# A change to a kernel

A Trainium2 kernel in raw Bass. Each change is traced through the code before it is run; then its result is given, and at the end why.

## The inputs

From the reference program:

~~~python
kernel_name = 'mk_seq_preln_d2_jaxref_r8_33eab3'
~~~

The reference program's inputs, by name, type and shape:

~~~text
L0_attn_X: float32 [4, 512, 256]
L0_attn_ln_g: float32 [256]
L0_attn_ln_b: float32 [256]
L0_attn_Wq: float32 [256, 256]
L0_attn_bq: float32 [256]
L0_attn_Wk: float32 [256, 256]
L0_attn_bk: float32 [256]
L0_attn_Wv: float32 [256, 256]
L0_attn_bv: float32 [256]
L0_attn_Wo: float32 [256, 256]
L0_attn_bo: float32 [256]
L0_ffn_gate_W_packed: int32 [2048, 128]
L0_ffn_gate_scales: float32 [2048, 8]
L0_ffn_up_W_packed: int32 [2048, 128]
L0_ffn_up_scales: float32 [2048, 8]
L0_ffn_down_W_packed: int32 [256, 1024]
L0_ffn_down_scales: float32 [256, 64]
L1_attn_Wq: float32 [256, 256]
L1_attn_bq: float32 [256]
L1_attn_Wk: float32 [256, 256]
L1_attn_bk: float32 [256]
L1_attn_Wv: float32 [256, 256]
L1_attn_bv: float32 [256]
L1_attn_Wo: float32 [256, 256]
L1_attn_bo: float32 [256]
L1_ffn_gate_w: float32 [64, 256]
L1_ffn_w_gate_up: float32 [64, 352, 256]
L1_ffn_w_down: float32 [64, 256, 176]
L1_ffn_ws_gate_up: float32 [704, 256]
L1_ffn_ws_down: float32 [256, 352]
~~~

## The kernel

This version passes the check below. Parts that the changes do not touch are left out, as marked.

~~~python
from contextlib import ExitStack
import numpy as np
import concourse.bass as bass
from concourse import mybir
F32 = mybir.dt.float32
F32R = mybir.dt.float32r
BF16 = mybir.dt.bfloat16
I32 = mybir.dt.int32
U32 = mybir.dt.uint32
ALU = mybir.AluOpType
ACT = mybir.ActivationFunctionType
AX_X = mybir.AxisListType.X
P = 128
D = 256
T = 2048
S = 512
B = T // S
CT = 4
CHUNK = CT * P
NCH = T // CHUNK
KD = D // P
NTT = T // P
LN_EPS = 1e-5
NEG = -1e30
class Scope:
    def __init__(self, nc, ctx, tag):
        self.nc, self.ctx, self.tag = nc, ctx, tag
    def sbuf(self, name, shape, dt=F32):
        return self.ctx.enter_context(self.nc.sbuf_tensor(f"{self.tag}_{name}", shape, dt))
    def psum(self, name, shape, dt=F32):
        return self.ctx.enter_context(self.nc.psum_tensor(f"{self.tag}_{name}", shape, dt))
    def sem(self, name):
        return self.ctx.enter_context(self.nc.semaphore(f"{self.tag}_{name}"))
def make_constants(nc, x_dram, x_sb, ident, ident_bf, mask_q):
    with ExitStack() as ctx:
        s = Scope(nc, ctx, "const")
        x_loaded, filled, shaped = s.sem("x_loaded"), s.sem("filled"), s.sem("shaped")
        block = ctx.enter_context(nc.Block())
        @block.sync
        def _(sp):
            for c in range(NCH):
                sp.dma_start(x_sb[:, c * CT:(c + 1) * CT, :],
                             x_dram[c].rearrange("(i p) d -> p i d", p=P)).then_inc(x_loaded, 16)
            sp.wait_ge(x_loaded, 16 * NCH)
        @block.gpsimd
        def _(pool):
            for t in (ident, ident_bf, mask_q):
                pool.memset(t[:, :], 0.0).then_inc(filled, 1)
            pool.wait_ge(filled, 3)
            for t in (ident, ident_bf):
                pool.affine_select(out=t[:, :], in_=t[:, :], compare_op=ALU.not_equal, fill=1.0, base=0,
                                   pattern=[[-1, P]], channel_multiplier=1).then_inc(shaped, 1)
            pool.affine_select(out=mask_q[:, :], in_=mask_q[:, :], compare_op=ALU.is_ge, fill=NEG, base=0,
                               pattern=[[-1, P]], channel_multiplier=1).then_inc(shaped, 1)
            pool.wait_ge(shaped, 3)
# ... lines 56 to 63 left out
class NormStats:
    def __init__(self, s, n=CT, tag=""):
        self.n = n
        self.stats = s.sbuf(f"stats{tag}", [P, n, 6])
        self.mv = s.sbuf(f"mv{tag}", [P, n, 2])
        self.var = s.sbuf(f"var{tag}", [P, n])
        self.inv = s.sbuf(f"inv{tag}", [P, n])
        self.root = s.sbuf(f"root{tag}", [P, n])
        self.tmp = s.sbuf(f"tmp{tag}", [P, n])
        self.rstd = s.sbuf(f"rstd{tag}", [P, n])
        self.inv_done = s.sem(f"inv_done{tag}")
        self.root_done = s.sem(f"root_done{tag}")
    def mean(self, i):
        return self.mv[:, i, 0:1]
    def on_vector(self, dve, tile, turn=0):
# ... lines 79 to 96 left out
    def on_scalar(self, act, turn=0):
# ... lines 98 to 101 left out
def project_qkv(nc, tag, x_sb, ident, w, affine, q_dram, k_dram, v_dram, heads, pitch):
    hd = D // heads
    with ExitStack() as ctx:
# ... lines 105 to 136 left out
        block = ctx.enter_context(nc.Block())
        NQ = 2 * KD
        @block.sync
        def _(sp):
# ... lines 141 to 162 left out
        def _(pool):
            pool.memset(vs[:, :, :], 0.0).then_inc(v_columns_set, 1)
            pool.wait_ge(v_columns_set, 1)
            for i in range(CT):
                pool.memset(v4[:, i, :, hd:hd + 1], 1.0).then_inc(v_columns_set, 1)
        @block.vector
        def _(dve):
# ... lines 170 to 191 left out
            def body(c, more):
# ... lines 193 to 195 left out
                for n in range(NQ):
                    j, m = n // KD, n % KD
                    dve.wait_ge(hi_done, c * NQ + n + 1)
                    dve.scalar_tensor_tensor(out=lo[:, j, m, :], in0=ps_qk[:, n, :], scalar=bqk[:, j, m:m + 1],
                                             in1=hi[:, j, m, :], op0=ALU.add, op1=ALU.subtract).then_inc(lo_done, 1)
                wait(dve, v_stored, c * 16)
                for b in range(2):
                    dve.wait_ge(v_done, c * 2 + b + 1)
                    dve.tensor_tensor(v4[:, 2 * b:2 * b + 2, :, 0:hd],
                                      ps_v[:, b, :, :].rearrange("p i (h c) -> p i h c", c=hd),
                                      bv[:, :].rearrange("p (h c) -> p h c", c=hd).unsqueeze(1)
                                      .to_broadcast([P, 2, heads, hd]), ALU.add).then_inc(v_written, 1)
# ... lines 208 to 213 left out
        def _(act):
# ... lines 215 to 238 left out
        def _(pe):
            def turn(c):
# ... lines 241 to 273 left out
class Unit:
    def __init__(self, t, c):
        self.t, self.c = t, c
        self.n = t * SLOTS + c
        self.slot = c % SLOTS
        self.turn = t + c // SLOTS
    def plus(self, d):
        return Unit(self.t, self.c + d)
    def exists(self):
        return not isinstance(self.n, int) or 0 <= self.n < UNITS
def attention(nc, tag, ident, ident_bf, mask_q, q_dram, k_dram, v_dram, att_dram,
# ... lines 285 to 289 left out
    rows = hu * pitch
    last_part = len(parts) - 1
    n_loads = sum(len(q) + len(k) for q, k in parts)
    with ExitStack() as ctx:
# ... lines 294 to 327 left out
        block = ctx.enter_context(nc.Block())
        def loop(eng, body):
            for u in range(-1, SLOTS):
                body(Unit(0, u))
            with eng.Fori(1, UNITS // SLOTS - 1) as t:
                for c in range(SLOTS):
                    body(Unit(t, c))
            for u in range(UNITS - SLOTS, UNITS + 2):
                body(Unit(0, u))
# ... lines 337 to 350 left out
        def _(sp):
# ... lines 352 to 365 left out
            def load_maxima(u):
# ... lines 367 to 369 left out
                for r in range(2):
                    sp.dma_start(qs[last_part][u.slot][NEG_ROW + r:NEG_ROW + r + 1, :, :].bitcast(F32),
                                 neg_t[r * nt:(r + 1) * nt, :]).then_inc(neg_loaded[u.slot], 16)
# ... lines 373 to 394 left out
        def set_rows(eng, stacks, is_k, z):
            stack, zeroed = stacks[last_part][z], zero_rows_set[z]
            ins = eng.memset(stack[64:P, :, :].bitcast(F32), 0.0)
            if is_k:
                ins.then_inc(zeroed, 1)
                eng.wait_ge(zeroed, 1)
# ... lines 401 to 405 left out
        def _(pool):
            set_rows(pool, qs, 0, 0)
            for z in range(1, SLOTS):
                set_rows(pool, qs, 0, z)
                set_rows(pool, ks, 1, z)
            def mask(u):
                if not u.exists():
                    return
                for n in range(nx):
                    pool.wait_ge(exp_done, u.n * nx + n + 1)
                    pool.sem_inc(exp_seen, 1)
                    diagonal = pt[:, 2 * n:2 * n + 2, 0:P]
                    pool.affine_select(out=diagonal, in_=diagonal, compare_op=ALU.is_ge, fill=0.0, base=0,
                                       pattern=[[0, 2], [1, P]], channel_multiplier=-1).then_inc(masked, 1)
            if causal:
                loop(pool, lambda u: mask(u.plus(-1)))
        @block.tensor
        def _(pe):
            def scores_q(u, step, part):
# ... lines 425 to 431 left out
                if step == 0 and part == 0:
                    pe.wait_ge(qk_loaded[z], (u.turn + 1) * 16 * n_loads)
                of_step = len(groups[step])
                for n in range((part * of_step + 1) // 2, ((part + 1) * of_step + 1) // 2):
                    g = group(step, n)
                    wait(pe, max_done, u.n * ng + g - 1)
                    bank = (u.c * ng + g) % 2
# ... lines 439 to 449 left out
            def scores_k(u, j, part):
# ... lines 451 to 453 left out
                if j == 0 and part == 0:
                    pe.wait_ge(neg_loaded[z], (u.turn + 1) * 32)
# ... lines 456 to 464 left out
            def values(u, j):
# ... lines 466 to 468 left out
                if j == 0:
                    pe.wait_ge(v_loaded[z], (u.turn + 1) * 16)
# ... lines 471 to 488 left out
            def turn_maxima(u):
# ... lines 490 to 493 left out
                pe.transpose(ps_tr[0:2 * nt, 0:P], neg[:, :, :].bitcast(F32).rearrange("p r n -> p (r n)"),
                             ident[:, :]).then_inc(neg_turned, 1)
# ... lines 496 to 516 left out
        def _(act):
# ... lines 518 to 532 left out
            def copy_maxima(u):
# ... lines 534 to 537 left out
                if w.exists():
                    act.wait_ge(neg_loaded[w.slot], (w.turn + 1) * 32)
# ... lines 540 to 551 left out
        def _(dve):
# ... lines 553 to 561 left out
            def split_maxima(u):
                if not u.exists():
                    return
                dve.drain()
                wait(dve, neg_turned, u.n)
                dve.tensor_scalar(neg[:, 0, :], mx[:, :, :].rearrange("p h i -> p (h i)"), -1.0, None, ALU.mult)
                dve.drain()
# ... lines 569 to 571 left out
                dve.drain()
            def normalize(u):
# ... lines 574 to 579 left out
                dve.drain()
                dve.tensor_tensor(att[:, :, :].rearrange("p i (h c) -> p i h c", c=hd), out[:, :, :, 0:hd],
                                  rsum[:, :, :, :].to_broadcast([P, CT, hu, hd]), ALU.mult).then_inc(normalized, 1)
# ... lines 583 to 592 left out
def project_out(nc, tag, x_sb, ident, wo, bo, att_dram, decoder=None, n_decoded=0, xn_all=None):
    with ExitStack() as ctx:
# ... lines 595 to 598 left out
        at = [s.sbuf(f"at{z}", [P, CT, D]) for z in range(2)]
        att_t = [s.sbuf(f"att_t{z}", [P, KD, CHUNK]) for z in range(2)]
        ps_t = s.psum("ps_t", [P, 2, KD, CHUNK])
        ps_y = s.psum("ps_y", [P, CT, S])
        weights_loaded = s.sem("weights_loaded")
        loaded = [s.sem(f"loaded{z}") for z in range(2)]
# ... lines 605 to 608 left out
        added = s.sem("added")
        block = ctx.enter_context(nc.Block())
        @block.sync
        def _(sp):
            def load(c):
                sp.dma_start(at[c % 2][:, :, :], att_dram[c * CHUNK:(c + 1) * CHUNK, :]
                             .rearrange("(i p) f -> p i f", p=P)).then_inc(loaded[c % 2], 16)
            load(0)
            sp.dma_start(b[:, :], bo.partition_broadcast(P)).then_inc(weights_loaded, 16)
            sp.dma_start(w[:, :, :], wo.rearrange("(k p) n -> p k n", p=P)).then_inc(weights_loaded, 16)
            load(1)
            for n in range(max(NCH - 2, n_decoded)):
                if n < n_decoded:
                    decoder.load(sp, n)
                if n < NCH - 2:
                    sp.wait_ge(turned, n + 1)
                    load(n + 2)
        @block.gpsimd
        def _(pool):
            pool.wait_ge(weights_loaded, 32)
            for i in range(NTT):
                pool.tensor_tensor(x_sb[:, i, :], x_sb[:, i, :], b[:, :], ALU.add).then_inc(biased, 1)
            for n in range(n_decoded):
                decoder.multiply(pool, n)
        @block.tensor
        def _(pe):
            def turn(c):
                pe.wait_ge(loaded[c % 2], 16 * (c // 2) + 16)
# ... lines 637 to 644 left out
            for c in range(NCH):
# ... lines 646 to 648 left out
                for i in range(CT):
                    wait(pe, added, (c - 1) * CT + i + 1)
# ... lines 651 to 655 left out
        def _(act):
            def copy(c):
                act.wait_ge(turned, c + 1)
                wait(act, made, (c - 1) * CT)
                act.activation(att_t[c % 2][:, :, :], ps_t[:, c % 2, :, :], ACT.Copy).then_inc(copied, 1)
            copy(0)
            for n in range(max(NCH, n_decoded)):
                if n + 1 < NCH:
                    copy(n + 1)
                if n < n_decoded:
                    decoder.halve(act, n)
                    decoder.convert(act, n)
                if ns and n < NCH:
                    ns.on_scalar(act, n)
        @block.vector
        def _(dve):
            if decoder:
                decoder.set_table(dve)
            for c in range(NCH):
                if c < n_decoded:
                    decoder.look_up(dve, c)
                for i in range(CT):
                    dve.wait_ge(biased, c * CT + i + 1)
                    dve.wait_ge(made, c * CT + i + 1)
                    dve.tensor_tensor(x_sb[:, c * CT + i, :], x_sb[:, c * CT + i, :], ps_y[:, i, 0:D], ALU.add)\
                        .then_inc(added, 1)
                if ns:
                    dve.drain()
                    ns.on_vector(dve, lambda i: x_sb[:, c * CT + i, :], c)
                    for i in range(CT):
                        t = c * CT + i
                        dve.tensor_scalar(xn_all[:, t, :], x_sb[:, t, :], ns.mean(i), ns.rstd[:, i:i + 1],
                                          ALU.subtract, ALU.mult)
            for n in range(NCH, n_decoded):
                decoder.look_up(dve, n)
def mlp(nc, tag, x_sb, ident, w_gate, w_up, w_down, sizes, func, xn_all=None, on_sync=None, on_gpsimd=None,
        on_vector=None, decoder=None, n_decoded=0, first=None, split=False):
    nm = len(sizes)
    starts = [sum(sizes[:m]) for m in range(nm)]
    with ExitStack() as ctx:
# ... lines 696 to 705 left out
        ps_y = s.psum("ps_y", [P, 2, S])
# ... lines 707 to 715 left out
        added = s.sem("added")
        block = ctx.enter_context(nc.Block())
# ... lines 718 to 731 left out
        def _(dve):
# ... lines 733 to 735 left out
            def norm(c):
                wait(dve, turned, c)
                for i in range(CT):
# ... lines 739 to 743 left out
                    dve.tensor_scalar(xn[:, i:i + 1, :], x_sb[:, tile, :], ns.mean(i), ns.rstd[:, i:i + 1],
                                      ALU.subtract, ALU.mult).then_inc(normed, 1)
# ... lines 746 to 750 left out
            def body(c, more):
# ... lines 752 to 770 left out
                for i in range(CT):
                    dve.wait_ge(made, c * CT + i + 1)
                    tile = x_sb[:, bass.ds(c * CT + i, 1), :]
                    dve.tensor_tensor(tile, tile, ps_y[:, i % 2, 0:D].unsqueeze(1), ALU.add).then_inc(added, 1)
# ... lines 775 to 781 left out
        def _(act):
# ... lines 783 to 806 left out
        def _(pe):
            def turn(c):
# ... lines 809 to 814 left out
            def body(c, more):
# ... lines 816 to 831 left out
                for i in range(CT):
                    wait(pe, added, c * CT + i - 1)
# ... lines 834 to 842 left out
class Decoder:
    def __init__(self, s, codes, scales, out, order):
        self.codes, self.scales, self.out, self.order = codes, scales, out, order
        self.n = len(order)
        self.code = [s.sbuf(f"code{z}", [P, PIECE], I32) for z in range(2)]
        self.scale = [s.sbuf(f"scale{z}", [P, PIECE]) for z in range(2)]
        self.half = [s.sbuf(f"half{z}", [P, PIECE]) for z in range(2)]
        self.table = s.sbuf("table", [P, 1], I32)
        self.shift = s.sbuf("shift", [P, 2, PIECE], I32)
        self.product = s.sbuf("product", [P, 2, PIECE])
        self.mag = s.sbuf("mag", [P, 2, PIECE], I32)
        self.magf = s.sbuf("magf", [P, 2, PIECE])
        self.sign = s.sbuf("sign", [P, 2, PIECE], I32)
        self.signed = [s.sbuf(f"signed{z}", [P, 2, PIECE], I32) for z in range(2)]
        self.loaded = [s.sem(f"loaded{z}") for z in range(2)]
        self.halved = s.sem("halved")
        self.read = s.sem("read")
        self.converted = s.sem("converted")
        self.multiplied = s.sem("multiplied")
        self.high_done = s.sem("high_done")
        self.low_done = s.sem("low_done")
# ... lines 864 to 870 left out
    def load(self, sp, n):
        z, (w, cols) = n % 2, self.place(n)
        wait(sp, self.read, n - 1)
        sp.dma_start(self.code[z][:, :], self.codes[w][:, cols]).then_inc(self.loaded[z], 16)
        sp.dma_start(self.scale[z][:, :], self.scales[w][:, cols].unsqueeze(1).to_broadcast([8, 16, PIECE]))\
            .then_inc(self.loaded[z], 16)
    def set_table(self, dve):
        dve.memset(self.table[:, :], TABLE)
        dve.drain()
    def look_up(self, dve, n):
# ... lines 881 to 883 left out
        dve.wait_ge(self.loaded[z], 32 * (n // 2 + 1))
# ... lines 885 to 888 left out
        dve.drain()
# ... lines 890 to 895 left out
        dve.drain()
        wait(dve, self.converted, n)
        dve.tensor_scalar(self.mag[:, :, :], self.shift[:, :, :], 15, None, ALU.bitwise_and).then_inc(self.read, 1)
    def halve(self, act, n):
        z = n % 2
        act.wait_ge(self.loaded[z], 32 * (n // 2 + 1))
# ... lines 902 to 911 left out
    def multiply(self, pool, n):
        z, (w, cols) = n % 2, self.place(n)
        if n and self.is_pair(n - 1):
            w1, cols1 = self.place(n - 1)
            done = self.pairs_before(n)
            pool.wait_ge(self.high_done, done)
            pool.tensor_tensor(self.out[w1][1][:, :, cols1], self.product[:, :, :],
                               self.out[w1][0][:, :, cols1].bitcast(F32), ALU.subtract).then_inc(self.low_done, 1)
# ... lines 920 to 922 left out
        pool.tensor_tensor(out, self.magf[:, :, :], self.signed[z][:, :, :].bitcast(F32),
                           ALU.mult).then_inc(self.multiplied, 1)
NE = 64
TOP = 6
FE = 176
FEP = FE // 2
FPAD = 96
# ... lines 930 to 939 stand in the diff
        row = s.sbuf("row", [P, NTT, 1])
        row2 = s.sbuf("row2", [P, NTT, 1])
        shifted = s.sbuf("shifted", [P, NTT, NE])
        exps = s.sbuf("exps", [P, NTT, NE])
        scores = s.sbuf("scores", [P, NTT, NE])
        idx = s.sbuf("idx", [P, NTT, 8], U32)
        idxf = s.sbuf("idxf", [P, NTT, 8], BF16)
        mask = [s.sbuf(f"mask{z}", [P, NTT, NE], BF16) for z in range(2)]
        mask_bf = s.sbuf("mask_bf", [P, NTT, NE], BF16)
        before = s.sbuf("before", [P, P], BF16)
# ... lines 950 to 952 left out
        tiles = s.sbuf("tiles", [P, NE])
# ... lines 954 to 958 left out
        owner = s.sbuf("owner", [P, 2, 1])
        owner_i = s.sbuf("owner_i", [P, 2], I32)
# ... lines 961 to 966 left out
        filled = s.sem("filled")
        shaped = s.sem("shaped")
# ... lines 969 to 978 left out
        block = ctx.enter_context(nc.Block())
        @block.sync
        def _(sp):
            sp.dma_start(gw[:, :, :], gate_w.rearrange("(p k) n -> p k n", k=KD)).then_inc(gw_loaded, 16)
            n = load_shared(sp, shared_loaded)
            sp.wait_ge(owned, 1)
            sp.dma_start(expert_dram.rearrange("(p j) -> p j", p=P), owner_i[:, :]).then_inc(owner_stored, 16)
            sp.wait_ge(owner_stored, 16)
            sp.wait_ge(shared_loaded, n)
        @block.gpsimd
        def _(pool):
            pool.memset(ones[:, :], 1.0).then_inc(filled, 1)
            pool.wait_ge(filled, 1)
            pool.affine_select(out=before[:, :], in_=ones[:, :], compare_op=ALU.is_gt, fill=0.0, base=0,
                               pattern=[[1, P]], channel_multiplier=-1).then_inc(shaped, 1)
            pool.iota(iota_e[:, :], pattern=[[1, NE]], base=0, channel_multiplier=0,
# ... lines 995 to 1000 stand in the diff
                act.wait_ge(turned, i + 1)
                if i >= 2:
                    act.wait_ge(logits_done, i - 1)
                act.activation(xt[:, i % 2, :, :], ps_t[:, i % 2, 0:KD * P].rearrange("p (k t) -> p k t", k=KD),
                               ACT.Copy).then_inc(xt_ready, 1)
            act.wait_ge(shifted_done, 1)
            act.activation(exps[:, :, :], shifted[:, :, :], ACT.Exp).then_inc(exps_done, 1)
        @block.tensor
        def _(pe):
            pe.wait_ge(gw_loaded, 16)
            def turn(i):
# ... lines 1012 to 1017 left out
            for i in range(NTT):
                if i + 1 < NTT:
                    turn(i + 1)
                pe.wait_ge(xt_ready, i + 1)
                if i >= 2:
                    pe.wait_ge(logits_copied, i - 1)
                for k in range(KD):
# ... lines 1025 to 1031 stand in the diff
                for j in range(i):
                    pe.matmul(out, ones[:, :], mask_bf[:, j, :], start=j == 0, stop=False)
                pe.matmul(out, before[:, :], mask_bf[:, i, :], start=i == 0, stop=True)
            for j in range(NTT):
                ins = pe.matmul(ps_n[:, 0:NE], ones[:, :], mask_bf[:, j, :], start=j == 0, stop=j == NTT - 1)
            ins.then_inc(placed, 1)
        @block.vector
        def _(dve):
# ... lines 1040 to 1042 left out
            dve.drain()
            full = [P, NTT, NE]
            dve.tensor_reduce(row[:, :, :], logits[:, :, :], AX_X, ALU.max)
            dve.drain()
# ... lines 1047 to 1050 left out
            dve.drain()
            dve.reciprocal(row2[:, :, :], row[:, :, :])
            dve.drain()
            dve.tensor_tensor(scores[:, :, :], exps[:, :, :], row2[:, :, :].to_broadcast(full), ALU.mult)
            dve.drain()
            for i in range(NTT):
                dve.max(top[:, i, :], scores[:, i, :])
            dve.drain()
            for i in range(NTT):
                dve.max_index(idx[:, i, :], top[:, i, :], scores[:, i, :])
            dve.tensor_reduce(row[:, :, :], top[:, :, 0:TOP], AX_X, ALU.add)
            dve.drain()
            dve.tensor_copy(idxf[:, :, :], idx[:, :, :])
# ... lines 1064 to 1075 stand in the diff
                out = mask[(k + 1) % 2] if k < TOP - 1 else mask_bf
                ins = dve.tensor_tensor(out[:, :, :], mask[k % 2][:, :, :], chosen[:, k, :, :], ALU.add)
            ins.then_inc(mask_done, 1)
            dve.wait_ge(placed, 1)
            dve.tensor_scalar(count[:, :], ps_n[:, 0:NE], float(P - 1), None, ALU.add)
            dve.drain()
            dve.tensor_scalar(tiles_i[:, :], count[:, :], P.bit_length() - 1, None, ALU.logical_shift_right)
            dve.drain()
            dve.tensor_copy(tiles[:, :], tiles_i[:, :])
            dve.drain()
            dve.tensor_copy(incl[0][:, :], tiles[:, :])
            z, d = 0, 1
            while d < NE:
                dve.drain()
# ... lines 1090 to 1092 left out
            dve.drain()
# ... lines 1094 to 1097 left out
            dve.drain()
            dve.tensor_scalar(start[:, :], incl[1 - z][:, :], float(P), None, ALU.mult)
            dve.tensor_reduce(owner[:, :, :], passed[:, :, :], AX_X, ALU.add)
            dve.drain()
            dve.tensor_scalar(owner_i[:, :], owner[:, :, 0], float(NE - 1), None, ALU.min).then_inc(owned, 1)
            half = NTT // 2
            for b in range(2):
# ... lines 1105 to 1112 stand in the diff
        self.scattered = s.sem("scattered")
    def pick(self, dve, c):
        tiles = bass.ds(c * CT, CT)
        dve.tensor_tensor(self.picked[:, :, :, :], self.chosen[:, :, tiles, :],
                          self.slot[:, tiles, :].unsqueeze(1).to_broadcast([P, TOP, CT, NE]), ALU.mult)
        dve.drain()
        dve.tensor_reduce(self.slot_f[:, :, :, :], self.picked[:, :, :, :], AX_X, ALU.add)
        dve.drain()
        dve.tensor_copy(self.slots[:, :, tiles], self.slot_f[:, :, :, 0]).then_inc(self.slots_ready, 1)
    def send(self, pool):
        for i in range(NTT):
            if i % CT == 0:
                pool.wait_ge(self.slots_ready, i // CT + 1)
# ... lines 1126 to 1156 stand in the diff
        gs = s.sbuf("gs", [P, FE])
        hid = s.sbuf("hid", [P, 2 * FPAD])
        ht = [s.sbuf(f"ht{z}", [FPAD, 2, P]) for z in range(2)]
        y = [s.sbuf(f"y{z}", [P, D]) for z in range(R)]
        ps_x = s.psum("ps_x", [P, S])
        ps_gu = s.psum("ps_gu", [P, G, S])
        ps_h = s.psum("ps_h", [P, S])
        ps_y = s.psum("ps_y", [P, G, S])
        pads_set = s.sem("pads_set")
        cells_loaded = [s.sem(f"cells_loaded{z}") for z in range(R // G)]
        x_loaded = [s.sem(f"x_loaded{z}") for z in range(R)]
# ... lines 1168 to 1171 left out
        gu_done = s.sem("gu_done")
        acted = s.sem("acted")
        gated = s.sem("gated")
        h_turned = s.sem("h_turned")
# ... lines 1176 to 1182 stand in the diff
                self.t, self.c = t, c
                self.n = t * R + c
                self.slot, self.bank = c % R, c % G
                self.turn = t + c // R
            def plus(self, d):
                return Tile(self.t, self.c + d)
            def exists(self):
                return not isinstance(self.n, int) or 0 <= self.n < NTILE
        TURNS = NTILE // R
        def loop(eng, body):
            for u in range(-2, R):
                body(Tile(0, u))
            with eng.Fori(1, TURNS - 2) as t:
                for c in range(R):
                    body(Tile(t, c))
            for u in range((TURNS - 2) * R, NTILE + 1):
                body(Tile(0, u))
        @block.sync
        def _(sp):
            def load(u, first):
# ... lines 1203 to 1209 left out
                sp.wait_ge(pads_set, z + 1) if first else sp.wait_ge(y_done, last)
                if z % G == G - 1 and next_group.exists():
                    sp.wait_ge(cells_loaded[next_group.slot // G], 16 * (next_group.turn + 1))
                sp.dma_start(wd[z][0:FEP, :, :], w2[bass.ds(e, 1)].rearrange("o (p k) d -> p (o k) d", k=2))\
                    .then_inc(wd_loaded[z], 16)
            def load_cells(u):
                sp.dma_start(cells[u.slot // G][:, :], expert_dram[bass.ds(u.n, G)].unsqueeze(0))\
                    .then_inc(cells_loaded[u.slot // G], 16)
            def step(u, first, more=True):
# ... lines 1219 to 1224 stand in the diff
            for u in range(R):
                step(Tile(0, u), True)
            with sp.Fori(1, TURNS - 1) as t:
                for c in range(R):
                    step(Tile(t, c), False)
            for u in range((TURNS - 1) * R, NTILE):
                step(Tile(0, u), False, u + R - G + 1 < NTILE)
        @block.tensor
        def _(pe):
            def turn_x(u):
                if not u.exists():
                    return
# ... lines 1237 to 1243 stand in the diff
                    return
                pe.wait_ge(wgu_loaded[u.slot], 16 * (u.turn + 1))
                pe.wait_ge(xt_ready, u.n + 1)
                if u.plus(-G).exists():
# ... lines 1248 to 1260 left out
            def down(u):
                if not u.exists():
                    return
                pe.wait_ge(wd_loaded[u.slot], 16 * (u.turn + 1))
                pe.wait_ge(ht_ready, u.n + 1)
                if u.plus(-G).exists():
                    pe.wait_ge(y_copied, u.n - G + 1)
# ... lines 1268 to 1270 left out
                ins.then_inc(y_done, 1)
# ... lines 1272 to 1279 left out
        def _(act):
            def copy_x(u):
# ... lines 1282 to 1286 left out
                act.activation(xt[:, u.bank, :, :], ps_x[:, 0:KD * P].rearrange("p (k t) -> p k t", k=KD), ACT.Copy)\
                    .then_inc(xt_ready, 1)
            def gate(u):
                if not u.exists():
                    return
# ... lines 1292 to 1317 stand in the diff
                if not u.exists():
                    return
                dve.wait_ge(acted, u.n + 1)
                wait(dve, h_turned, u.n)
                dve.tensor_tensor(hid[:, 0:FE], gs[:, :], ps_gu[:, u.bank, FE:2 * FE], ALU.mult).then_inc(gated, 1)
            def copy_h(u):
# ... lines 1324 to 1326 left out
                if u.plus(-2).exists():
                    dve.wait_ge(y_done, u.n - 1)
                dve.tensor_copy(ht[u.c % 2][:, :, :], ps_h[0:FPAD, 0:2 * P].rearrange("p (k t) -> p k t", k=2))\
                    .then_inc(ht_ready, 1)
# ... lines 1331 to 1341 stand in the diff
            for z in range(R):
# ... lines 1343 to 1413 stand in the diff
                        for n in ("gate", "up"))
# ... lines 1415 to 1429 stand in the diff
            [P] * (MLP // P), ACT.Gelu_apprx_tanh, on_sync=on_sync, on_gpsimd=on_gpsimd,
            decoder=decoder, n_decoded=beside_projection, first=lambda m: 2 * (m * P // PIECE + 1), split=True)
def program(nc, a, y):
    with ExitStack() as ctx:
        s = Scope(nc, ctx, "all")
        x_sb = s.sbuf("x", [P, NTT, D])
        ident = s.sbuf("ident", [P, P])
        ident_bf = s.sbuf("ident_bf", [P, P], BF16)
        mask_q = s.sbuf("mask_q", [P, P], BF16)
        q_dram = nc.dram_tensor("q_parts", [2, D, T], F32, kind="Internal").ap()
# ... lines 1440 to 1446 stand in the diff
            affine = (a["L0_attn_ln_g"], a["L0_attn_ln_b"]) if layer == 0 else None
            v_dram = nc.dram_tensor(f"v{layer}", [T, heads * pitch], F32, kind="Internal").ap()
            scale = (D // heads) ** -0.5 if layer == 0 else SCALE_1
            project_qkv(nc, f"qkv{layer}", x_sb, ident, w, affine, q_dram, k_dram, v_dram, heads, pitch)
# ... lines 1451 to 1463 stand in the diff
def kernel(**inputs):
    import concourse.bacc as bacc
    from concourse.bass_utils import run_bass_kernel_spmd
    inp = {n: np.asarray(v) for n, v in inputs.items()}
# ... lines 1468 to 1476 left out
    gs, us, ds = (inp[f"L0_ffn_{n}_scales"] for n in ("gate", "up", "down"))
# ... lines 1478 to 1495 left out
~~~

## The check

Each version is built for the chip and then run in the instruction-level simulator with its race detector on. The run must end, and the outputs must be finite and agree with the reference within bounds. A version can fail by a data race, a semaphore race, a deadlock, NaN or inf, wrong values, a read of memory that it has not written, or a refusal by the build. The simulator fills memory that was never written with NaN and refuses most reads of bytes that still belong to an earlier tile.

## Change 1, to the kernel above

~~~diff
--- before.py
+++ after.py
@@ -930,10 +930,18 @@
 NTILE = (T * TOP - NE) // P + NE
 NSLOT = NTILE * P
 TOP_EPS = 1e-20
-def route(nc, tag, ident, gate_w, xn_all, weights, chosen, slot, expert_dram, load_shared):
+ROW_W = D
+ROW_ID = D + TOP
+ROW_AT = D + 2 * TOP
+ROW = D + 16
+SUMS = 3
+SUM_ROWS = T + P
+def route(nc, tag, ident, gate_w, rows, chosen, slot, expert_dram, load_shared):
+    xn_all = rows[:, :, 0:D]
     with ExitStack() as ctx:
         s = Scope(nc, ctx, tag)
         gw = s.sbuf("gw", [P, KD, NE])
+        token = s.sbuf("token", [P, NTT], I32)
         xt = s.sbuf("xt", [P, 2, KD, P])
         logits = s.sbuf("logits", [P, NTT, NE])
         top = s.sbuf("top", [P, NTT, 8])
@@ -995,6 +1003,7 @@
                       allow_small_or_imprecise_dtypes=True).then_inc(shaped, 1)
             pool.iota(iota_t[:, :], pattern=[[1, 2]], base=0, channel_multiplier=2,
                       allow_small_or_imprecise_dtypes=True).then_inc(shaped, 1)
+            pool.iota(token[:, :], pattern=[[P, NTT]], base=0, channel_multiplier=1).then_inc(shaped, 1)
         @block.scalar
         def _(act):
             for i in range(NTT):
@@ -1025,7 +1034,7 @@
                     ins = pe.matmul(ps_l[:, i % 2, 0:NE], xt[:, i % 2, k, :], gw[:, k, :],
                                     start=k == 0, stop=k == KD - 1)
                 ins.then_inc(logits_done, 1)
-            pe.wait_ge(shaped, 3)
+            pe.wait_ge(shaped, 4)
             pe.wait_ge(mask_done, 1)
             for i in range(NTT):
                 out = ps_pos[:, i // (NTT // 2), i % (NTT // 2), :]
@@ -1064,12 +1073,15 @@
             dve.tensor_scalar(row2[:, :, :], row[:, :, :], TOP_EPS, None, ALU.add)
             dve.drain()
             dve.reciprocal(row[:, :, :], row2[:, :, :])
-            dve.wait_ge(shaped, 3)
+            dve.wait_ge(shaped, 4)
             for k in range(TOP):
                 dve.tensor_tensor(chosen[:, k, :, :], iota_e[:, :].unsqueeze(1).to_broadcast(full),
                                   idxf[:, :, k:k + 1].to_broadcast(full), ALU.is_equal)
             dve.drain()
-            dve.tensor_tensor(weights[:, :, :], top[:, :, 0:TOP], row[:, :, :].to_broadcast([P, NTT, TOP]), ALU.mult)
+            dve.tensor_tensor(rows[:, :, ROW_W:ROW_W + TOP], top[:, :, 0:TOP],
+                              row[:, :, :].to_broadcast([P, NTT, TOP]), ALU.mult)
+            dve.tensor_copy(rows[:, :, ROW_ID:ROW_ID + TOP], idx[:, :, 0:TOP])
+            dve.tensor_copy(rows[:, :, ROW_AT:ROW_AT + 1].bitcast(I32), token[:, :].unsqueeze(2))
             dve.tensor_tensor(mask[0][:, :, :], chosen[:, 0, :, :], chosen[:, 1, :, :], ALU.add)
             for k in range(2, TOP):
                 dve.drain()
@@ -1105,8 +1117,8 @@
                 dve.tensor_tensor(slot[:, b * half:(b + 1) * half, :], ps_pos[:, b, :, :],
                                   start[:, :].unsqueeze(1).to_broadcast([P, half, NE]), ALU.add)
 class Scatter:
-    def __init__(self, s, xn_all, chosen, slot, slots, sorted_dram):
-        self.xn_all, self.chosen, self.slot, self.slots, self.dram = xn_all, chosen, slot, slots, sorted_dram
+    def __init__(self, s, rows, chosen, slot, slots, sorted_dram):
+        self.rows, self.chosen, self.slot, self.slots, self.dram = rows, chosen, slot, slots, sorted_dram
         self.picked = s.sbuf("picked", [P, TOP, CT, NE])
         self.slot_f = s.sbuf("slot_f", [P, TOP, CT, 1])
         self.slots_ready = s.sem("slots_ready")
@@ -1126,31 +1138,51 @@
             for k in range(TOP):
                 pool.indirect_dma_start(out=self.dram[:, :],
                                         out_offset=bass.IndirectOffsetOnAxis(ap=self.slots[:, k, i:i + 1], axis=0),
-                                        in_=self.xn_all[:, i, :], in_offset=None).then_inc(self.scattered, 16)
+                                        in_=self.rows[:, i, :], in_offset=None).then_inc(self.scattered, 16)
         pool.wait_ge(self.scattered, 16 * TOP * NTT)
-ZERO = 1024
-class ZeroFill:
-    def __init__(self, s, dram):
-        self.zero = s.sbuf("zero", [P, ZERO])
-        self.zero_set, self.zeroed = s.sem("zero_set"), s.sem("zeroed")
-        self.flat = dram.rearrange("(p r) d -> p (r d)", p=P)
+FILL = 3
+class EmptySlots:
+    def __init__(self, s, sorted_dram, sums):
+        self.empty = s.sbuf("empty", [P, FILL, ROW])
+        self.spare = s.sbuf("spare", [P, 1], I32)
+        self.spare_set, self.zero_set, self.row_set = s.sem("spare_set"), s.sem("zero_set"), s.sem("row_set")
+        self.filled = s.sem("filled")
+        self.slots = sorted_dram.rearrange("(r p) d -> p r d", p=P)
+        self.sums = [a.rearrange("(r p) d -> p r d", p=P) for a in sums]
     def set(self, pool):
-        pool.memset(self.zero[:, :], 0.0).then_inc(self.zero_set, 1)
+        pool.memset(self.empty[:, :, :], 0.0).then_inc(self.zero_set, 1)
+        pool.iota(self.spare[:, :], pattern=[[0, 1]], base=T, channel_multiplier=1).then_inc(self.spare_set, 1)
     def store(self, sp):
+        n = 0
         sp.wait_ge(self.zero_set, 1)
-        size = self.flat.shape[1]
-        starts = range(0, size, ZERO)
-        for a in starts:
-            n = min(ZERO, size - a)
-            sp.dma_start(self.flat[:, a:a + n], self.zero[:, 0:n]).then_inc(self.zeroed, 16)
-        sp.wait_ge(self.zeroed, 16 * len(starts))
-def experts(nc, tag, ident, w1, w2, expert_dram, sorted_dram, out_dram):
+        for a in self.sums:
+            rows = a.shape[1]
+            for r in range(0, rows, FILL):
+                m = min(FILL, rows - r)
+                sp.dma_start(a[:, r:r + m, :], self.empty[:, 0:m, 0:D]).then_inc(self.filled, 16)
+                n += 1
+        sp.wait_ge(self.filled, 16 * n)
+        sp.wait_ge(self.spare_set, 1)
+        for r in range(FILL):
+            sp.dma_start(self.empty[:, r, ROW_AT:ROW_AT + 1].bitcast(I32), self.spare[:, :]).then_inc(self.row_set, 16)
+        sp.wait_ge(self.row_set, 16 * FILL)
+        for r in range(0, NTILE, FILL):
+            m = min(FILL, NTILE - r)
+            sp.dma_start(self.slots[:, r:r + m, :], self.empty[:, 0:m, :]).then_inc(self.filled, 16)
+            n += 1
+        sp.wait_ge(self.filled, 16 * n)
+def experts(nc, tag, ident, w1, w2, expert_dram, sorted_dram, sums):
     R = 6
     G = 3
     with ExitStack() as ctx:
         s = Scope(nc, ctx, tag)
         cells = [s.sbuf(f"cells{z}", [1, G], I32) for z in range(R // G)]
-        x = [s.sbuf(f"x{z}", [P, D]) for z in range(R)]
+        x = [s.sbuf(f"x{z}", [P, ROW]) for z in range(R)]
+        owner_i = s.sbuf("owner_i", [P, NTILE], I32)
+        owner = s.sbuf("owner", [P, NTILE])
+        picked = s.sbuf("picked", [P, TOP])
+        share = [s.sbuf(f"share{z}", [P, 1]) for z in range(R)]
+        at = [s.sbuf(f"at{z}", [P, 1], U32) for z in range(R)]
         wgu = [s.sbuf(f"wgu{z}", [P, KD, 2 * FE]) for z in range(R)]
         wd = [s.sbuf(f"wd{z}", [FPAD, 2, D]) for z in range(R)]
         xt = s.sbuf("xt", [P, G, KD, P])
@@ -1176,7 +1208,9 @@
         ht_ready = s.sem("ht_ready")
         y_done = s.sem("y_done")
         y_copied = s.sem("y_copied")
-        y_stored = [s.sem(f"y_stored{z}") for z in range(R)]
+        y_added = [s.sem(f"y_added{z}") for z in range(R)]
+        owner_loaded = s.sem("owner_loaded")
+        shared_out = s.sem("shared_out")
         block = ctx.enter_context(nc.Block())
         class Tile:
             def __init__(self, t, c):
@@ -1219,6 +1253,7 @@
                 load(u, first)
                 if u.slot % G == G - 1 and more:
                     load_cells(u.plus(R - G + 1))
+            sp.dma_start(owner_i[:, :], expert_dram[0:NTILE].partition_broadcast(P)).then_inc(owner_loaded, 16)
             for u in range(0, R, G):
                 load_cells(Tile(0, u))
             sp.wait_ge(cells_loaded[0], 16)
@@ -1237,7 +1272,7 @@
                 wait(pe, xt_ready, u.n)
                 pe.wait_ge(x_loaded[u.slot], 16 * (u.turn + 1))
                 for k in range(KD):
-                    ins = pe.transpose(ps_x[:, k * P:(k + 1) * P], x[u.slot][:, k::KD], ident[:, :])
+                    ins = pe.transpose(ps_x[:, k * P:(k + 1) * P], x[u.slot][:, k:D:KD], ident[:, :])
                 ins.then_inc(x_turned, 1)
             def gate_up(u):
                 if not u.exists():
@@ -1292,26 +1327,19 @@
                 act.wait_ge(gu_done, u.n + 1)
                 wait(act, gated, u.n)
                 act.activation(gs[:, :], ps_gu[:, u.bank, 0:FE], ACT.Silu).then_inc(acted, 1)
-            def store(u):
-                if not u.exists():
-                    return
-                act.wait_ge(y_copied, u.n + 1)
-                act.dma_start(out_dram[bass.ds(u.n * P, P), :], y[u.slot][:, :]).then_inc(y_stored[u.slot], 16)
             def load_x(u):
-                if u.exists():
-                    act.dma_start(x[u.slot][:, :], sorted_dram[bass.ds(u.n * P, P), :]).then_inc(x_loaded[u.slot], 16)
+                if not u.exists():
+                    return
+                if u.plus(-R).exists():
+                    act.wait_ge(shared_out, u.n - R + 1)
+                act.dma_start(x[u.slot][:, :], sorted_dram[bass.ds(u.n * P, P), :]).then_inc(x_loaded[u.slot], 16)
             for u in range(R):
                 load_x(Tile(0, u))
             def body(u):
                 copy_x(u.plus(2))
                 gate(u.plus(1))
-                if u.plus(2).exists():
-                    load_x(u.plus(2 + R))
-                store(u.plus(-2))
+                load_x(u.plus(2 + R))
             loop(act, body)
-            store(Tile(0, NTILE - 1))
-            for z in range(R):
-                act.wait_ge(y_stored[z], 16 * ((NTILE - 1 - z) // R + 1))
         @block.vector
         def _(dve):
             def mul(u):
@@ -1331,11 +1359,23 @@
             def copy_y(u):
                 if not u.exists():
                     return
+                dve.wait_ge(y_done, u.n + 1)
+                dve.tensor_scalar(y[u.slot][:, :], ps_y[:, u.bank, 0:D], share[u.slot][:, 0:1], None, ALU.mult)\
+                    .then_inc(y_copied, 1)
+            def take_share(u):
+                if not u.exists():
+                    return
                 if u.plus(-R).exists():
-                    dve.wait_ge(y_stored[u.slot], 16 * u.turn)
-                dve.wait_ge(y_done, u.n + 1)
-                dve.tensor_copy(y[u.slot][:, :], ps_y[:, u.bank, 0:D]).then_inc(y_copied, 1)
+                    dve.wait_ge(y_added[u.slot], 16 * u.turn)
+                dve.wait_ge(x_loaded[u.slot], 16 * (u.turn + 1))
+                dve.tensor_copy(at[u.slot][:, :], x[u.slot][:, ROW_AT:ROW_AT + 1].bitcast(U32))
+                dve.scalar_tensor_tensor(out=picked[:, :], in0=x[u.slot][:, ROW_ID:ROW_ID + TOP],
+                                         scalar=owner[:, bass.ds(u.n, 1)], in1=x[u.slot][:, ROW_W:ROW_W + TOP],
+                                         op0=ALU.is_equal, op1=ALU.mult, accum_out=share[u.slot][:, :])\
+                    .then_inc(shared_out, 1)
+                dve.drain()
             def body(u):
+                take_share(u.plus(2))
                 copy_h(u)
                 mul(u.plus(1))
                 copy_y(u.plus(-1))
@@ -1343,71 +1383,82 @@
                 dve.memset(wd[z][64:FPAD, :, :], 0.0).then_inc(pads_set, 1)
             dve.memset(hid[:, FE:2 * FPAD], 0.0).then_inc(pads_set, 1)
             dve.wait_ge(pads_set, R + 1)
+            dve.wait_ge(owner_loaded, 16)
+            dve.tensor_copy(owner[:, :], owner_i[:, :])
+            dve.drain()
             loop(dve, body)
-def gather_add(nc, tag, x_sb, weights, slots, out_dram, y_dram):
-    R = 6
+        @block.gpsimd
+        def _(pool):
+            def add(u):
+                if not u.exists():
+                    return
+                before = u.plus(-SUMS)
+                if before.exists():
+                    pool.wait_ge(y_added[before.slot], 16 * (before.turn + 1))
+                pool.wait_ge(y_copied, u.n + 1)
+                pool.indirect_dma_start(out=sums[u.c % SUMS][:, :],
+                                        out_offset=bass.IndirectOffsetOnAxis(ap=at[u.slot][:, 0:1], axis=0),
+                                        in_=y[u.slot][:, :], in_offset=None, compute_op=ALU.add)\
+                    .then_inc(y_added[u.slot], 16)
+            loop(pool, lambda u: add(u.plus(-1)))
+            for z in range(R):
+                pool.wait_ge(y_added[z], 16 * ((NTILE - 1 - z) // R + 1))
+def add_sums(nc, tag, x_sb, sums, y_dram):
     with ExitStack() as ctx:
         s = Scope(nc, ctx, tag)
-        got = [s.sbuf(f"got{z}", [P, D]) for z in range(R)]
-        gathered = [s.sem(f"gathered{z}") for z in range(R)]
+        got = [[s.sbuf(f"got{c}_{k}", [P, CT, D]) for k in range(SUMS)] for c in range(NCH)]
+        loaded = [[s.sem(f"loaded{c}_{k}") for k in range(SUMS)] for c in range(NCH)]
         added = s.sem("added")
         stored = s.sem("stored")
         block = ctx.enter_context(nc.Block())
-        @block.gpsimd
-        def _(pool):
-            for i in range(NTT):
-                for k in range(TOP):
-                    n = i * TOP + k
-                    if n >= R:
-                        pool.wait_ge(added, n - R + 1)
-                    pool.indirect_dma_start(out=got[n % R][:, :], out_offset=None, in_=out_dram[:, :],
-                                            in_offset=bass.IndirectOffsetOnAxis(ap=slots[:, k, i:i + 1], axis=0))\
-                        .then_inc(gathered[n % R], 16)
+        @block.scalar
+        def _(act):
+            for c in range(NCH):
+                for k in range(SUMS):
+                    act.dma_start(got[c][k][:, :, :], sums[k][c * CHUNK:(c + 1) * CHUNK, :]
+                                  .rearrange("(i p) d -> p i d", p=P)).then_inc(loaded[c][k], 16)
         @block.vector
         def _(dve):
-            for i in range(NTT):
-                for k in range(TOP):
-                    n = i * TOP + k
-                    dve.wait_ge(gathered[n % R], 16 * (n // R + 1))
-                    if n:
-                        dve.wait_ge(added, n)
-                    dve.scalar_tensor_tensor(out=x_sb[:, i, :], in0=got[n % R][:, :], scalar=weights[:, i, k:k + 1],
-                                             in1=x_sb[:, i, :], op0=ALU.mult, op1=ALU.add).then_inc(added, 1)
+            for c in range(NCH):
+                for k in range(SUMS):
+                    dve.wait_ge(loaded[c][k], 16)
+                    if k:
+                        dve.wait_ge(added, c * SUMS + k)
+                    tiles = x_sb[:, c * CT:(c + 1) * CT, :]
+                    dve.tensor_tensor(tiles, tiles, got[c][k][:, :, :], ALU.add).then_inc(added, 1)
         @block.sync
         def _(sp):
             for c in range(NCH):
-                sp.wait_ge(added, (c + 1) * CT * TOP)
+                sp.wait_ge(added, (c + 1) * SUMS)
                 sp.dma_start(y_dram[c].rearrange("(i p) d -> p i d", p=P), x_sb[:, c * CT:(c + 1) * CT, :])\
                     .then_inc(stored, 16)
             sp.wait_ge(stored, 16 * NCH)
-def moe(nc, ctx, x_sb, xn_all, ident, gate_w, w1, w2, ws_gate_up, ws_down, sorted_dram, y_dram):
+def moe(nc, ctx, x_sb, rows, ident, gate_w, w1, w2, ws_gate_up, ws_down, sorted_dram, sums, y_dram):
     FS = ws_down.shape[0]
     sizes = [P, P, FS - 2 * P]
     s = Scope(nc, ctx, "moe")
-    weights = s.sbuf("weights", [P, NTT, TOP])
     slots = s.sbuf("slots", [P, TOP, NTT], U32)
     sgu = s.sbuf("sgu", [P, KD, 2 * FS])
     sd = s.sbuf("sd", [P, len(sizes), D])
     chosen = s.sbuf("chosen", [P, TOP, NTT, NE], BF16)
     slot = s.sbuf("slot", [P, NTT, NE])
-    scatter = Scatter(s, xn_all, chosen, slot, slots, sorted_dram)
+    scatter = Scatter(s, rows, chosen, slot, slots, sorted_dram)
     expert_dram = nc.dram_tensor("tile_expert", [2 * P], I32, kind="Internal").ap()
-    out_dram = nc.dram_tensor("y_sorted", [NSLOT, D], F32, kind="Internal").ap()
     def load_shared(sp, loaded):
         sp.dma_start(sgu[:, :, :], ws_gate_up.rearrange("(p k) f -> p k f", k=KD)).then_inc(loaded, 16)
         for m, r in enumerate(sizes):
             sp.dma_start(sd[0:r, m, :], ws_down[m * P:m * P + r, :]).then_inc(loaded, 16)
         return 16 * (1 + len(sizes))
-    route(nc, "route", ident, gate_w, xn_all, weights, chosen, slot, expert_dram, load_shared)
+    route(nc, "route", ident, gate_w, rows, chosen, slot, expert_dram, load_shared)
     mlp(nc, "shared", x_sb, ident, sgu[:, :, 0:FS], sgu[:, :, FS:2 * FS], lambda m: sd[0:sizes[m], m, :],
         sizes, ACT.Silu,
-        xn_all=xn_all, on_gpsimd=scatter.send, on_vector=scatter.pick)
-    experts(nc, "experts", ident, w1, w2, expert_dram, sorted_dram, out_dram)
-    gather_add(nc, "combine", x_sb, weights, slots, out_dram, y_dram)
+        xn_all=rows[:, :, 0:D], on_gpsimd=scatter.send, on_vector=scatter.pick)
+    experts(nc, "experts", ident, w1, w2, expert_dram, sorted_dram, sums)
+    add_sums(nc, "combine", x_sb, sums, y_dram)
 MLP = 2048
 BLOCK = 32
 SCALE_1 = 0.5
-def decoded_mlp(nc, x_sb, ident, wo, bo, att_dram, codes, scales, sorted_dram):
+def decoded_mlp(nc, x_sb, ident, wo, bo, att_dram, codes, scales, sorted_dram, sums):
     with ExitStack() as ctx:
         s = Scope(nc, ctx, "mlp_w")
         w_gate, w_up = (tuple(s.sbuf(n + part, [P, KD, MLP], F32R) for part in ("_high", "_low"))
@@ -1415,15 +1466,15 @@
         w_down = s.sbuf("down", [P, KD, MLP])
         order = [(w, n) for n in range(MLP // PIECE) for w in (0, 1)] + [(2, n) for n in range(MLP // PIECE)]
         decoder = Decoder(s, codes, scales, [w_gate, w_up, w_down], order)
-        zeros = ZeroFill(s, sorted_dram)
+        slots = EmptySlots(s, sorted_dram, sums)
         beside_projection = 4
         project_out(nc, "out0", x_sb, ident, wo, bo, att_dram, decoder, beside_projection)
         def on_sync(sp):
             for n in range(beside_projection, decoder.n):
                 decoder.load(sp, n)
-            zeros.store(sp)
+            slots.store(sp)
         def on_gpsimd(pool):
-            zeros.set(pool)
+            slots.set(pool)
             for n in range(beside_projection, decoder.n):
                 decoder.multiply(pool, n)
         mlp(nc, "mlp", x_sb, ident, w_gate, w_up, lambda m: w_down[:, m % 2, m // 2 * D:(m // 2 + 1) * D],
@@ -1440,7 +1491,8 @@
         k_dram = nc.dram_tensor("k_parts", [2, D, T], F32, kind="Internal").ap()
         att_dram = nc.dram_tensor("att", [T, D], F32, kind="Internal").ap()
         first_sem = nc.free_semaphores[0]
-        sorted_dram = nc.dram_tensor("x_sorted", [NSLOT, D], F32, kind="Internal").ap()
+        sorted_dram = nc.dram_tensor("x_sorted", [NSLOT, ROW], F32, kind="Internal").ap()
+        sums = [nc.dram_tensor(f"y_sum{k}", [SUM_ROWS, D], F32, kind="Internal").ap() for k in range(SUMS)]
         make_constants(nc, a["L0_attn_X"], x_sb, ident, ident_bf, mask_q)
         for layer, heads, pitch, causal, parts in ((0, 16, 32, True, PARTS_16), (1, 4, 66, False, PARTS_64)):
             w = {n: a[f"L{layer}_attn_{n}"] for n in ("Wq", "bq", "Wk", "bk", "Wv", "bv", "Wo", "bo")}
@@ -1451,13 +1503,14 @@
             attention(nc, f"att{layer}", ident, ident_bf, mask_q, q_dram, k_dram, v_dram, att_dram,
                       heads, pitch, causal, parts, scale)
             if layer == 1:
-                xn_all = s.sbuf("xn_all", [P, NTT, D])
-                project_out(nc, "out1", x_sb, ident, w["Wo"], w["bo"], att_dram, xn_all=xn_all)
+                rows = s.sbuf("rows", [P, NTT, ROW])
+                project_out(nc, "out1", x_sb, ident, w["Wo"], w["bo"], att_dram, xn_all=rows[:, :, 0:D])
             else:
-                decoded_mlp(nc, x_sb, ident, w["Wo"], w["bo"], att_dram, a["codes"], a["scales"], sorted_dram)
+                decoded_mlp(nc, x_sb, ident, w["Wo"], w["bo"], att_dram, a["codes"], a["scales"], sorted_dram,
+                            sums)
                 nc.all_engine_barrier(sems_to_clear=range(first_sem, nc.free_semaphores[0]))
-        moe(nc, ctx, x_sb, xn_all, ident, a["L1_ffn_gate_w"], a["L1_ffn_w_gate_up"], a["L1_ffn_w_down"],
-            a["L1_ffn_ws_gate_up"], a["L1_ffn_ws_down"], sorted_dram, y)
+        moe(nc, ctx, x_sb, rows, ident, a["L1_ffn_gate_w"], a["L1_ffn_w_gate_up"], a["L1_ffn_w_down"],
+            a["L1_ffn_ws_gate_up"], a["L1_ffn_ws_down"], sorted_dram, sums, y)
 def by_parity(m):
     r = m.shape[0]
     return m.reshape(r, MLP // D, P, 2).transpose(0, 1, 3, 2).reshape(r, MLP)
~~~

### Trace

1. Hunks in order.
- Constants: ROW_W=256, ROW_ID=262, ROW_AT=268, ROW=272, SUMS=3, SUM_ROWS=2176. `route` takes `rows`, and `xn_all` becomes a slice of it.
- `route`: new `token` iota; `shaped` waits go from 3 to 4; DVE writes weights, ids and token into `rows`.
- `Scatter`: sends 272-column rows.
- `EmptySlots` replaces `ZeroFill`: buffers `empty` and `spare`, four semaphores; fills `sums` and `sorted_dram`.
- `experts`: `x` widened; `owner`, `picked`, `share`, `at` added; `y_added` replaces `y_stored`; ACT loses its stores; DVE gains `take_share`; Pool gains accumulating scatters.
- `add_sums` replaces `gather_add`; `moe`, `decoded_mlp` and `program` are rewired.

2. Does `shaped` reach 4? In `route`, Pool increments it at `before`, `iota_e`, `iota_t` and the new `token`: four. PE and DVE both wait for 4, so DVE sees `token` before copying it. Closed by `pool.iota(token[:, :], ...).then_inc(shaped, 1)`.

3. Are the new `rows` columns right? `row` is written by `reciprocal`, the `chosen` ops follow, then `dve.drain()`, then the weights write. `idx` lies behind several drains. The id copy is U32 to F32; the token copy is integer to integer below 2^24, which fp32 internals keep exact. Token p of tile i is 128·i+p, the layout in which `x_sb` was loaded ("(i p) d -> p i d"). `add_sums` reads with the same layout. Indices agree.

4. Which columns of `rows` have no writer? 0:256 come from `project_out`, 256:262, 262:268 and 268:269 from `route`. Columns 269, 270 and 271 have none, yet `in_=self.rows[:, i, :]` sends them. Are those bytes NaN or read later? `rows` is created in layer 1, after the long layer-0 phases have used and released scoped SBUF. If addresses are handed out by scope, it starts just after `x`, `ident`, `ident_bf`, `mask_q`, where `mlp_w`'s 16 KiB high and low weights stood earlier, and those were written in full. The printed lines do not fix the address, so this is a residual risk. Downstream, the consumers of `x` name `k:D:KD`, `ROW_AT:ROW_AT + 1`, `ROW_ID:ROW_ID + TOP` and `ROW_W:ROW_W + TOP`; none touches 269 to 271. No value can reach an output from there.

5. `EmptySlots`. Sums have 2176/128=17 row groups; with FILL=3 that is 6 DMAs each, 18 in all. NTILE=(12288-64)//128+64=159, so 53 slot DMAs. SP waits 16·18=288 before overwriting `empty`'s index column, then `row_set` at 48, then 16·71=1136. Each `wait` counts all issued DMAs. Row r·128+p gets spare index 2048+p, at most 2175, inside SUM_ROWS. `empty` is [P,3,272], 3264 bytes against the old 4096. The later scatter in layer 1 is separated by `nc.all_engine_barrier`.

6. Are destination indices unique within one accumulating DMA? The Trainium skill's DMA page says a repeated index loses addends. A 128-row tile belongs to one expert, a token chooses an expert at most once, and empty rows in it hold distinct 2048+p. Unique.

7. Can two accumulating DMAs overlap on one sum? The same page says an accumulate's bytes are not held, so a semaphore wait is needed. Pool at tile n waits for tile n-3 by `pool.wait_ge(y_added[before.slot], 16 * (before.turn + 1))`. Tile 3: slot 0, 16. Tile 6: before 3, slot 3, 16. In the loop at t=2, c=0, the unit is Tile(2,-1), n=11, slot 5, turn 1; before is n=8, slot 2, turn 1, value 32, which is right. `u.c % SUMS` for c=-1 is 2, and 11%3=2. Same sum, serialized.

8. Coverage. TURNS=26; the head is u=-2..5, the loop 6..143 if `Fori`'s end is exclusive, the tail 144..159. Pool's add(u-1) covers 0..4, 5..142, 143..158. take_share(u+2) covers 0..7, 8..145, 146..158. ACT loads 0..5 first, then u+8: 6..13, 14..151, 152..158. Final Pool waits are (158-z)//6+1 per slot: 27 for z=0..2, 26 for 3..5. Matches 159.

9. Reuse of `x`. Load of n must follow PE's transpose and DVE's reads of n-6. ACT calls `copy_x(u.plus(2))` before `load_x(u.plus(2 + R))`, the same slot; copy_x's wait is left out, but it reads the transposed `ps_x`. The DVE side is `act.wait_ge(shared_out, u.n - R + 1)`. The `at` copy precedes the signalling instruction on DVE, which is a strict FIFO in the Trainium skill's PSUM page; the increment sits on the later engine instruction, so the earlier read precedes it. Covered.

10. Reuse of `y`, `at`, `share`. take_share(n) waits `y_added[u.slot]` at 16·turn before rewriting `at` and `share`, and copy_y(n) comes later on DVE, so `y` is protected too. For n=6 that is 16, tile 0 added. `dve.drain()` after the accumulator output guards `share` before `copy_y`. Pool waits `y_copied` u.n+1, behind that drain, before it uses `at` and `y`.

11. Cycle? ACT at u=0 loads 8, needing shared_out 3: DVE take_share(2), at DVE iteration 0. DVE iteration -1 needs mul(0), hence ACT gate(0), at ACT iteration -1. In general ACT iteration u needs DVE iteration u-1 finished, whose copy_y(u-2) and mul(u) rest on ACT steps through u-1. take_share(u+2) needs tile u-4 added, copied by DVE at iteration u-3. `owner_loaded` comes from SP's first DMA. PE's ordering is partly left out, but the printed dependencies go backwards only. No loop.

12. Values. `is_equal` of ids against `owner`, times weights, summed into `share`, is the weight of that expert. Empty rows give id 0, weight 0, share 0. `owner` is cast from I32 and drained. Scaling y by share, then summing three sums into `x_sb`, equals the old combine with another order of addition.

13. Operand legality. `scalar=owner[:, bass.ds(u.n, 1)]` is a register-offset [P,1] SBUF pointer scalar; the Trainium skill permits [P,1] pointers but does not say whether the offset may sit in a register. PSUM is used as one input in copy_y. Pool touches only SBUF and DRAM. The accumulating scatter is issued from Pool as the skill requires.

14. `add_sums`: 12 buffers of 4 KiB, each with its own semaphore; k=1 of chunk 0 waits `added` 1, and SP stores at 3, 6, 9, 12. Removed waits on `y_stored` went with the removed stores.

15. Weighing. Residual risks are the dynamic pointer scalar and the three unwritten columns of step 4; neither is shown to fail. The riskiest new access is the read-modify-write on `sums`, closed by the `before` wait on `y_added`. Forecast: a pass.

Verdict before the run: it passes the check (chance of passing: 75 in 100).

### Result

The version read memory that it had not written, or went out of bounds.

~~~text
RuntimeError: Attempt to read data for sbuf tensor all_rows (id: 139) accessed memory that's potentially conflicting with
  - att1_qs0_0 (line 29, 
~~~

## Trying a fix

Step 4 found columns 269 to 271 without a writer. `all_rows` is `rows`; line 29 is `Scope.sbuf`, where the released `att1_qs0_0` was allocated. `in_=self.rows[:, i, :]` reads all 272 columns, so those three need a write in `route`, before `send`.

~~~diff
--- before.py
+++ after.py
@@ -1083,4 +1083,5 @@
             dve.tensor_copy(rows[:, :, ROW_ID:ROW_ID + TOP], idx[:, :, 0:TOP])
             dve.tensor_copy(rows[:, :, ROW_AT:ROW_AT + 1].bitcast(I32), token[:, :].unsqueeze(2))
+            dve.memset(rows[:, :, ROW_AT + 1:ROW], 0.0)
             dve.tensor_tensor(mask[0][:, :, :], chosen[:, 0, :, :], chosen[:, 1, :, :], ALU.add)
             for k in range(2, TOP):
~~~

With 269:272 set, every column of `rows` has a writer before the scatter: 0:256, 256:262, 262:268, 268:269 and 269:272. The memset overlaps no other access in `route` and takes no buffer or semaphore, and it stands beside writes that reach Pool the same way. The first fault stopped the run early, so the accumulating scatters, the [P,1] scalar at a register offset and the final sums are still untried; they carry the remaining risk. Chance of passing: 82 in 100.

The patched version passed the check.

The pass confirms that columns 269 to 271 were the only fault that this check reports. The new memset removes the refused read: every column the scatter sends is defined, at the price of one more DVE instruction, with no wait added and no part of the change given up. No printed compute instruction uses the three columns after the transfer, so the patch changes only padding, not a result. The patched version was not run on a chip. The message itself gives line 29 for `att1_qs0_0`; the line of `attention` that allocates it through `Scope.sbuf` is left out.

## Why change 1 failed

The rule that decides the case is the simulator's, given in the check: most reads are refused where the bytes still belong to an earlier tile, this DMA's among them, whether or not anything uses the value. A DMA reads the full width of its `in_=`. Before the change `xn_all` was `[P, NTT, D]`, and normalization in `project_out` wrote all D columns that the scatter sent.

On a chip (not run) only the checker's rule is offended: the F32 words would be copied to `sorted_dram` and `x`, whose printed readers stop at `ROW_AT`.

The trace in hindsight. Step 4 found the three columns and the reading line, then dismissed them: "No value can reach an output from there." That answers whether results change, while the check also refuses the read itself.

The step also guessed that the bytes lay where the weights of `mlp_w` had stood, as though full earlier writes made the read safe. An earlier owner is precisely what is refused, and the code shows `rows` created after `attention` of layer 1 has closed its scope.

Step 15 repeated the mistake by listing the gap as "neither is shown to fail". The register-offset scalar that it doubted beside the gap stands unaltered in the patched version, which passed.

To carry over. When a change widens a row for a DMA and fills it field by field, add up the written columns against the width the DMA reads. Padding that nobody consumes still fails this check if the transfer reads it unwritten.
